# A change to a kernel

A Trainium2 kernel in raw Bass. Each change is traced through the code before it is run; then its result is given, and at the end why.

## The inputs

The reference program's inputs, by name, type and shape:

~~~text
x: float32 [8, 128, 512]
ctx_1024: float32 [8, 2048, 512]
L0_xattn_Wq: float32 [512, 16, 64]
L0_xattn_bq: float32 [16, 64]
L0_xattn_Wk: float32 [512, 16, 64]
L0_xattn_bk: float32 [16, 64]
L0_xattn_Wv: float32 [512, 16, 64]
L0_xattn_bv: float32 [16, 64]
L0_xattn_Wo: float32 [16, 64, 512]
L0_xattn_bo: float32 [512]
L0_attn_Wq: float32 [512, 512]
L0_attn_bq: float32 [512]
L0_attn_Wk: float32 [512, 512]
L0_attn_bk: float32 [512]
L0_attn_Wv: float32 [512, 512]
L0_attn_bv: float32 [512]
L0_attn_Wo: float32 [512, 512]
L0_attn_bo: float32 [512]
L0_ffn_wg: float32 [512, 8]
L0_ffn_W1: float32 [8, 512, 2048]
L0_ffn_b1: float32 [8, 2048]
L0_ffn_W2: float32 [8, 2048, 512]
L0_ffn_b2: float32 [8, 512]
~~~

## The kernel

This version passes the check below. Parts that the changes do not touch are left out, as marked.

~~~python
import concourse.bass as bass
from concourse import mybir
from contextlib import ExitStack
F32 = mybir.dt.float32
F32R = mybir.dt.float32r
I32 = mybir.dt.int32
U32 = mybir.dt.uint32
ALU = mybir.AluOpType
ACT = mybir.ActivationFunctionType
AX = mybir.AxisListType
P = 128
B = 8
D = 512
DT = D // P
TOK = B * P
S = 2048
ST = S // P
XH, DK = 16, 64
XG = 4
NCH = S // 512
EPS = 1e-5
# ... lines 22 to 24 left out
def cross_attention(nc, ctx, wk_split, wv_split, q_split, bk, ident, o_parts, row_scale, used, batches=B):
# ... lines 26 to 30 left out
    def fill_no(m, last=False):
# ... lines 32 to 35 left out
    with es:
        sb = lambda n, s, d: es.enter_context(nc.sbuf_tensor(n, s, d))
        ps = lambda n, s, d: es.enter_context(nc.psum_tensor(n, s, d))
        sem = lambda n: new_semaphore(nc, n, used)
# ... lines 40 to 42 left out
        wk = sb("wk_pairs", [P, 2, 2, DT, P], F32R)
        wv = sb("wv_group", [P, 2, DT, 256], F32R)
# ... lines 45 to 53 left out
        scale = sb("scale", [P, XH], F32)
# ... lines 55 to 82 left out
        def q_load(sp, b, g, i):
            for u in range(2):
                sp.dma_start(q[64 * u:64 * u + 64, i, :, :].bitcast(F32),
                             q_split[bass.ds((4 * g + i) * DK, DK), b, :, :]).then_inc(q_in[i], 16)
        def wv_load(sp, g):
            for n in range(2):
                sp.dma_start(wv[:, n, :, :].bitcast(F32), wv_split[n, :, :, 256 * g:256 * g + 256]).then_inc(wv_in, 16)
        def wk_load(sp, g, p):
            c = 256 * g + 128 * p
            for n in range(2):
                sp.dma_start(wk[:, p, n, :, :].bitcast(F32), wk_split[n, :, :, c:c + P]).then_inc(wk_in[p], 16)
# ... lines 94 to 96 left out
        def _(sp):
            def batch(b, last):
# ... lines 99 to 124 left out
                with nc.allow_non_contiguous_dma(reason="one number per token and head"):
                    sp.dma_start(row_scale[b, :, :], scale[:, :]).then_inc(scale_out, 16)
# ... lines 127 to 155 left out
        def _(pe):
# ... lines 157 to 200 left out
            def transpose(b, h, j):
                pe.wait_ge(exped, 64 * b + 4 * h + j + 1)
                if h or j:
                    pe.wait_ge(pt_lo, 64 * b + 4 * h + j)
                for k in range(4):
                    last = nc.tensor.transpose(pT[:, k, :], probs[:, P * (4 * j + k):P * (4 * j + k) + P], ident[:, :])
                last.then_inc(transposed, 1)
# ... lines 208 to 220 left out
            def batch(b, last):
# ... lines 222 to 245 left out
                weigh(b, XH - 1, 3)
            for u in range(ST):
# ... lines 248 to 250 left out
                else:
                    pe.wait_ge(ctx_in[u], 16)
                    for t in range(DT):
                        last = nc.tensor.transpose(pJ[:, u, P * t:P * t + P], stage[:, u, P * t:P * t + P], ident[:, :])
# ... lines 255 to 265 left out
        def _(act):
            def fill_hi_ctx(no, bk_, u):
                act.wait_ge(filled, no + 1)
                nc.scalar.copy(ctx_hi[:, :, P * u:P * u + P],
                               pJ[:, bk_, :].rearrange("p (t s) -> p t s", t=DT)).then_inc(fill_hi, 1)
            def fill_hi_vk(no, bk_, g, i, j):
                act.wait_ge(filled, no + 1)
                if i < 2:
                    n = 2 * (4 * i + j)
                    nc.scalar.copy(values[:, g % 2, n:n + 2, :, 0:DK],
                                   pJ[:, bk_, :].rearrange("p (s h k) -> p s h k", s=2, h=4)).then_inc(fill_hi, 1)
                    return
                for a in range(2):
                    x = 2 * (i - 2) + a
                    last = nc.scalar.activation(keys[0:DK, x, 512 * j:512 * j + 512], pJ[DK * a:DK * a + DK, bk_, :],
                                                ACT.Identity, bias=bk_sb[:, 4 * g + x:4 * g + x + 1])
                last.then_inc(fill_hi, 1)
            def exp(b, h, c):
# ... lines 284 to 286 left out
                nc.scalar.activation(probs[:, 512 * c:512 * c + 512], pS[:, 512 * c:512 * c + 512], ACT.Exp,
                                     bias=neg_max[:, h % 2:h % 2 + 1],
                                     accum_out=sums[:, h % XH, c:c + 1]).then_inc(exped, 1)
            def copy_o(b, h):
                act.wait_ge(weighed, 64 * b + 4 * h + 4)
                act.wait_ge(o_added, 16 * b + h + 1)
                nc.scalar.copy(o_copy[:, :], pO[:, 0:2 * P]).then_inc(o_copied, 1)
            def batch(b, last):
                for g in range(XG):
                    more = not (last and g == XG - 1)
                    for i in range(4):
                        h = 4 * g + i
                        for j in range(4):
# ... lines 300 to 307 left out
                            nc.scalar.copy(probsT[:, j % 2, :, 0, :], pT[:, :, :]).then_inc(pt_hi, 1)
# ... lines 309 to 321 left out
                copy_o(b, XH - 1)
# ... lines 323 to 335 left out
        def _(dve):
            def fill_lo_ctx(no, bk_, u):
                dve.wait_ge(fill_hi, no + 1)
                nc.vector.tensor_tensor(ctx_lo[:, :, P * u:P * u + P],
                                        pJ[:, bk_, :].rearrange("p (t s) -> p t s", t=DT),
                                        ctx_hi[:, :, P * u:P * u + P].bitcast(F32), ALU.subtract).then_inc(fill_lo, 1)
            def fill_lo_vk(no, bk_, g, i, j):
                dve.wait_ge(fill_hi, no + 1)
                if i < 2:
                    n = 2 * (4 * i + j)
                    nc.vector.tensor_tensor(values[:, g % 2, n:n + 2, :, DK:2 * DK],
                                            pJ[:, bk_, :].rearrange("p (s h k) -> p s h k", s=2, h=4),
                                            values[:, g % 2, n:n + 2, :, 0:DK].bitcast(F32),
                                            ALU.subtract).then_inc(fill_lo, 1)
                    return
                for a in range(2):
                    x = 2 * (i - 2) + a
                    last = nc.vector.scalar_tensor_tensor(
                        out=keys[DK:P, x, 512 * j:512 * j + 512], in0=pJ[DK * a:DK * a + DK, bk_, :],
                        scalar=bk_sb[:, 4 * g + x:4 * g + x + 1],
                        in1=keys[0:DK, x, 512 * j:512 * j + 512].bitcast(F32), op0=ALU.add, op1=ALU.subtract)
# ... lines 357 to 366 left out
            def row_sum(b, h):
# ... lines 368 to 370 left out
                if h == 0:
                    dve.wait_ge(scale_out, 16 * b + 16)
                nc.vector.reciprocal(scale[:, h:h + 1], total[:, h:h + 1]).then_inc(scaled, 1)
            def batch(b, last):
                for g in range(XG):
                    more = not (last and g == XG - 1)
                    for i in range(4):
                        h = 4 * g + i
                        for j in range(4):
                            m = 16 * g + 4 * i + j
                            k = m - FIRST_CTX
                            turn = not last and 0 <= k < ST // 2
                            if turn:
                                fill_lo_ctx(PRO + PER * b + ctx_no(2 * k), ctx_no(2 * k) % 2, 2 * k)
                            dve.wait_ge(pt_hi, 64 * b + 4 * h + j + 1)
                            nc.vector.tensor_tensor(probsT[:, j % 2, :, 1, :], pT[:, :, :],
                                                    probsT[:, j % 2, :, 0, :].bitcast(F32),
                                                    ALU.subtract).then_inc(pt_lo, 1)
                            if turn:
                                fill_lo_ctx(PRO + PER * b + ctx_no(2 * k + 1), ctx_no(2 * k + 1) % 2, 2 * k + 1)
                            if j == 0 and h:
                                add_o(b, h - 1)
                            if j == 0:
                                row_sum(b, h)
                            if j == 1 and (more or i < 3):
                                maxima(b, h + 1)
                            if more:
                                fill_lo_vk(PRO + PER * b + fill_no(m, last), fill_no(m) % 2, (g + 1) % XG, i, j)
                add_o(b, XH - 1)
            dve.sem_inc(o_added, 1)
            dve.sem_inc(o_out[0], 16)
            dve.sem_inc(o_out[1], 16)
            dve.sem_inc(scale_out, 16)
            dve.wait_ge(bias_in, 16)
            for u in range(ST):
                fill_lo_ctx(u, u % 2, u)
            for m in range(16):
                fill_lo_vk(ST + m, m % 2, 0, m // 4, m % 4)
            maxima(0, 0)
            if batches > 1:
                with dve.Fori(0, batches - 1) as b:
                    batch(b, False)
            batch(batches - 1, True)
def chain(eng, done):
    count = [0]
    def step(ins):
        count[0] += 1
        ins.then_inc(done, 1)
        eng.wait_ge(done, count[0])
    return step
def norm_steps(nc, dve, step, x, stats, mv, t):
    step(nc.vector.bn_stats(stats[:, t, :], x[:, t, :]))
    step(nc.vector.bn_aggr(mv[:, t, :], stats[:, t, :]))
def prepare(nc, x, wq, bq, wk, wv, ident, wk_split, wv_split, q_split, used):
    es = ExitStack()
    with es:
# ... lines 427 to 438 stand in the diff
        mv = sb("p_mv", [P, B, 2], F32)
        veps = sb("p_veps", [P, B], F32)
        std = sb("p_std", [P, B], F32)
        rstd = sb("p_rstd", [P, B], F32)
        q32 = sb("p_q32", [P, 2, 512], F32)
# ... lines 444 to 450 stand in the diff
        made = sem("p_made")
        step_done = sem("p_step")
# ... lines 453 to 459 stand in the diff
        q_hi, q_parts = sem("p_qhi"), sem("p_qparts")
        w_hi, w_lo = sem("p_whi"), sem("p_wlo")
# ... lines 462 to 481 stand in the diff
            sp.wait_ge(w_out, 64)
            for n in range(2):
                sp.wait_ge(q_out[n], 16 * 8)
        @block.gpsimd
        def _(pool):
            nc.gpsimd.memset(ident[:, :], 0.0).then_inc(made, 1)
# ... lines 488 to 511 stand in the diff
                    dve.wait_ge(q_out[n % 2], 16 * (n // 2))
                q4 = q32[:, n % 2, :].rearrange("p (b t) -> p b t", b=4)
                nc.vector.tensor_copy(qb[:, n % 2, :, 0, :], q4).then_inc(q_hi, 1)
                dve.wait_ge(q_hi, n + 1)
                nc.vector.tensor_tensor(qb[:, n % 2, :, 1, :], q4, qb[:, n % 2, :, 0, :].bitcast(F32),
# ... lines 517 to 560 stand in the diff
def self_attention(nc, x, xo, x_bv, x_bo, o_parts, row_scale, wq, bq, wk, bk, wv, bv, wo, bo, ident, x1, used):
    es = ExitStack()
    with es:
        sb = lambda n, s, d, e=es: e.enter_context(nc.sbuf_tensor(n, s, d))
        ps = lambda n, s, d, e=es: e.enter_context(nc.psum_tensor(n, s, d))
        sem = lambda n: new_semaphore(nc, n, used)
        BF16 = mybir.dt.bfloat16
        v_sb = sb("s_v", [P, B, D], F32)
        AT = sb("s_AT", [P, NM, P], F32)
        s_ = sb("s_rowsum", [P, NM], F32)
        ls = sb("s_ls", [P, NM], F32)
        NQ = NM // 4
        def four(n):
            return slice(4 * n, 4 * n + 4)
        def over(t, n):
            return t[:, four(n)].unsqueeze(2).to_broadcast([P, 4, P])
        half = ExitStack()
        w_p = sb("s_wp", [P, 3, 2, DT, D], F32R, half)
        q_sb = sb("s_q", [P, DT, TOK], F32, half)
        k_sb = sb("s_k", [P, DT, TOK], F32, half)
        bqk = sb("s_bqk", [P, 2, DT], F32, half)
        bq8 = sb("s_bq8", [P, DT], F32, half)
        bvb = sb("s_bv", [P, D], F32, half)
        mv = sb("s_mv", [P, B, 2], F32, half)
        rstd = sb("s_rstd", [P, B], F32, half)
        with half:
            with ExitStack() as s1:
                xo_sb = sb("a_xo", [P, XH // 2, D], F32, s1)
                ua = sb("a_ua", [P, 2, 2, XH // 2, P], F32, s1)
                us = sb("a_us", [P, XH // 2, P], F32, s1)
                oT = sb("a_oT", [P, 2, XH // 2, P], F32, s1)
                rs = sb("a_rs", [P, B, XH], F32, s1)
                rsx = sb("a_rsx", [P, XH // 2, P], F32, s1)
                xbo = sb("a_xbo", [P, D], F32, s1)
                xbv = sb("a_xbv", [P, XH // 2], F32, s1)
                w_raw = sb("a_w", [P, DT, D], F32, s1)
                stats = sb("a_stats", [P, B, 6], F32, s1)
                veps = sb("a_veps", [P, B], F32, s1)
                std = sb("a_std", [P, B], F32, s1)
                pR = ps("a_pR", [P, 2, 2, 4, P], F32, s1)
                pY = ps("a_pY", [P, 2, D], F32, s1)
                pB = ps("a_pB", [P, D], F32, s1)
                xs_in, xo_in, rs_in, c_in = (sem(n) for n in ("a_xs_in", "a_xo_in", "a_rs_in", "a_c_in"))
                w_in, w_hi, w_lo = sem("a_w_in"), sem("a_w_hi"), sem("a_w_lo")
                u_in = [sem("a_u_in0"), sem("a_u_in1")]
                widened, spread, added, merged = sem("a_widened"), sem("a_spread"), sem("a_added"), sem("a_merged")
                bias_made, bias_ready = sem("a_bias_made"), sem("a_bias_ready")
                projected, xb_done = sem("a_projected"), sem("a_xb")
                step_done, var_ready, std_ready = sem("a_step"), sem("a_var"), sem("a_std")
                x1_done = sem("a_x1")
                block = s1.enter_context(nc.Block())
                @block.sync
                def _(sp):
                    def u_load(b):
                        for n in range(2):
                            for u in range(2):
                                sp.dma_start(ua[DK * u:DK * u + DK, b % 2, n, :, :],
                                             o_parts[b].rearrange("(a u) k t -> u k a t", u=2)[u, DK * n:DK * n + DK, :, :]
# ... lines 619 to 626 left out
                    for out, src in ((xbo, x_bo), (bvb, bv)):
                        sp.dma_start(out[:, :], src.rearrange("(a d) -> a d", a=1).to_broadcast([P, D])).then_inc(c_in, 16)
                    u_load(1)
                    sp.dma_start(x1[:, :, :], x.rearrange("b p d -> p b d")).then_inc(xs_in, 16)
                    for b in range(2, B):
                        sp.wait_ge(added, b - 1)
                        u_load(b)
                        if b % 2 == 0:
                            n = b // 2 - 1
                            if n:
                                sp.wait_ge(w_lo, n)
                            sp.dma_start(w_raw[:, :, :], (wq, wk, wv)[n].rearrange("(t p) d -> p t d", p=P)).then_inc(w_in, 16)
                    sp.wait_ge(w_in, 48)
                @block.tensor
                def _(pe):
                    def spread_scales(b):
# ... lines 643 to 645 left out
                        for a in range(XH // 2):
                            last = nc.tensor.transpose(pR[:, b % 2, a // 4, a % 4, :], rsx[:, a, :], ident[:, :])
# ... lines 648 to 650 left out
                    for a in range(XH // 2):
                        last = nc.tensor.matmul(pB[:, :], xbv[:, a:a + 1].to_broadcast([P, P]), xo_sb[:, a, :],
                                                start=a == 0, stop=a == XH // 2 - 1)
                    last.then_inc(bias_made, 1)
                    for b in range(B):
# ... lines 656 to 660 left out
                        for a in range(XH // 2):
                            last = nc.tensor.matmul(pY[:, b % 2, :], oT[:, b % 2, a, :], xo_sb[:, a, :],
                                                    start=a == 0, stop=a == XH // 2 - 1)
                        last.then_inc(projected, 1)
                @block.gpsimd
                def _(pool):
                    for b in range(B):
# ... lines 668 to 672 left out
                        if b == 0:
                            pool.wait_ge(bias_ready, 1)
                            pool.wait_ge(xs_in, 16)
                        nc.gpsimd.tensor_tensor(x1[:, b, :], x1[:, b, :], xbo[:, :], ALU.add).then_inc(xb_done, 1)
                        if b in (3, 5, 7):
                            n = b // 2 - 1
                            pool.wait_ge(w_hi, n + 1)
                            nc.gpsimd.tensor_tensor(w_p[:, n, 1, :, :], w_raw[:, :, :], w_p[:, n, 0, :, :].bitcast(F32),
                                                    ALU.subtract).then_inc(w_lo, 1)
                @block.vector
                def _(dve):
                    step = chain(dve, step_done)
                    def residual(b):
# ... lines 686 to 689 left out
                        norm_steps(nc, dve, step, x1, stats, mv, b)
                    for b in range(B):
# ... lines 692 to 695 left out
                        nc.vector.tensor_tensor(oT[:, b % 2, :, :], us[:, :, :],
                                                pR[:, b % 2, :, :, :].rearrange("p a b t -> p (a b) t"), ALU.mult).then_inc(merged, 1)
                        if b == 0:
                            dve.wait_ge(c_in, 64)
                            dve.wait_ge(bias_made, 1)
                            nc.vector.tensor_tensor(xbo[:, :], pB[:, :], xbo[:, :], ALU.add).then_inc(bias_ready, 1)
# ... lines 702 to 704 left out
                    nc.vector.tensor_scalar_add(veps[:, :], mv[:, :, 1], EPS).then_inc(var_ready, 1)
                    step(nc.vector.tensor_scalar(bq8[:, :], bqk[:, 0, :], DK ** -0.5, None, ALU.mult))
                    dve.wait_ge(std_ready, 1)
                    step(nc.vector.reciprocal(rstd[:, :], std[:, :]))
                @block.scalar
                def _(act):
                    act.wait_ge(rs_in, 16)
                    for b in range(B):
                        if b:
                            act.wait_ge(spread, b)
                        nc.scalar.copy(rsx[:, :, :].rearrange("p a (u k) -> p (a u) k", u=2),
                                       rs[:, b, :].unsqueeze(2).to_broadcast([P, XH, DK])).then_inc(widened, 1)
                        if b in (3, 5, 7):
                            n = b // 2 - 1
                            act.wait_ge(w_in, 16 * n + 16)
                            nc.scalar.copy(w_p[:, n, 0, :, :], w_raw[:, :, :]).then_inc(w_hi, 1)
                    act.wait_ge(var_ready, 1)
                    nc.scalar.activation(std[:, :], veps[:, :], ACT.Sqrt).then_inc(std_ready, 1)
            with ExitStack() as s2:
                lm = AT
                xn = sb("b_xn", [P, 2, D], F32, s2)
                xT = sb("b_xT", [P, 2, DT, TOK], F32R, s2)
                ex = sb("b_ex", [P, 2, 4, P], F32, s2)
                nm = sb("b_nm", [P, NM], F32, s2)
                pt = ps("b_pt", [P, 2, DT, P], F32, s2)
                pw = ps("b_pw", [P, 2, 512], F32, s2)
                pL = ps("b_pL", [P, 2, 4, P], F32, s2)
                normed, x_turned, x_hi, x_lo = (sem(n) for n in ("b_normed_x", "b_x_turned", "b_x_hi", "b_x_lo"))
                made, qk_out, v_out = sem("b_made"), sem("b_qk_out"), sem("b_v_out")
# ... lines 734 to 738 left out
                def _(pe):
                    def x_turn(t):
                        pe.wait_ge(normed, t + 1)
                        if t >= 2:
                            pe.wait_ge(x_lo, t - 1)
                        for c in range(DT):
                            last = nc.tensor.transpose(pt[:, t % 2, c, :], xn[:, t % 2, P * c:P * c + P], ident[:, :])
                        last.then_inc(x_turned, 1)
                    def queries_keys(n):
                        hf, s, a = n // 8, n // 4 % 2, n % 4
                        pe.wait_ge(x_lo, 4 * hf + 4)
                        if n >= 2:
                            pe.wait_ge(qk_out, n - 1)
                        for t in range(DT):
                            for k, (w, c) in enumerate(((0, 0), (0, 1), (1, 0))):
                                last = nc.tensor.matmul(pw[:, n % 2, :], w_p[:, s, w, t, P * a:P * a + P],
                                                        xT[:, c, t, 512 * hf:512 * hf + 512],
                                                        start=t + k == 0, stop=t == DT - 1 and k == 2)
                        last.then_inc(made, 1)
                    def values(b):
# ... lines 759 to 762 left out
                        for t in range(DT):
                            for k, (c, w) in enumerate(((0, 0), (1, 0), (0, 1))):
                                last = nc.tensor.matmul(pw[:, b % 2, :], xT[:, c, t, P * b:P * b + P], w_p[:, 2, w, t, :],
                                                        start=t + k == 0, stop=t == DT - 1 and k == 2)
                        last.then_inc(made, 1)
                    def score(n):
# ... lines 769 to 772 left out
                        for k in range(4):
                            h = 2 * k + n % 2
                            r = slice(DK * (h % 2), DK * (h % 2) + DK)
# ... lines 776 to 778 left out
                    for t in range(4):
                        x_turn(t)
                    for n in range(8):
                        queries_keys(n)
                        if n < 4:
                            x_turn(4 + n)
# ... lines 785 to 791 left out
                def _(act):
                    def hi(t):
                        act.wait_ge(x_turned, t + 1)
                        nc.scalar.copy(xT[:, 0, :, P * t:P * t + P], pt[:, t % 2, :, :]).then_inc(x_hi, 1)
                    def queries_keys(n):
                        hf, s, a = n // 8, n // 4 % 2, n % 4
                        act.wait_ge(made, n + 1)
                        nc.scalar.activation((q_sb, k_sb)[s][:, a, 512 * hf:512 * hf + 512], pw[:, n % 2, :], ACT.Identity,
                                             bias=bq8[:, a:a + 1] if s == 0 else bqk[:, 1, a:a + 1],
                                             scale=DK ** -0.5 if s == 0 else 1.0).then_inc(qk_out, 1)
# ... lines 802 to 806 left out
                    for t in range(4):
                        hi(t)
# ... lines 809 to 821 left out
                def _(dve):
# ... lines 823 to 830 left out
                    def normalise(t):
                        if t >= 2:
                            dve.wait_ge(x_turned, t - 1)
                        nc.vector.tensor_scalar(xn[:, t % 2, :], x1[:, t, :], mv[:, t, 0:1], rstd[:, t:t + 1],
                                                ALU.subtract, ALU.mult).then_inc(normed, 1)
                    def lo(t):
                        dve.wait_ge(x_hi, t + 1)
                        nc.vector.tensor_tensor(xT[:, 1, :, P * t:P * t + P], pt[:, t % 2, :, :],
                                                xT[:, 0, :, P * t:P * t + P].bitcast(F32), ALU.subtract).then_inc(x_lo, 1)
                    def values(b):
                        dve.wait_ge(made, 16 + b + 1)
# ... lines 842 to 860 left out
        with ExitStack() as s3:
# ... lines 862 to 867 left out
            with ExitStack() as s4:
# ... lines 869 to 874 left out
                normed, turned, maxed, exped = (sem(n) for n in ("c_normed", "c_turned", "c_maxed", "c_exped"))
# ... lines 876 to 885 left out
                def _(sp):
                    sp.dma_start(wo_sb[:, :, :], wo.rearrange("(t p) d -> p t d", p=P)).then_inc(wo_in, 16)
                    sp.dma_start(bo_sb[:, :], bo.rearrange("(a d) -> a d", a=1).to_broadcast([P, D])).then_inc(wo_in, 16)
                @block.gpsimd
                def _(pool):
                    def rows(n):
                        if n >= 2:
                            pool.wait_ge(turned, n - 1)
                        nc.gpsimd.tensor_tensor(la[:, n % 2, :, :], AT[:, four(n), :], over(ls, n), ALU.subtract).then_inc(normed, 1)
                    def t_third(n):
                        pool.wait_ge(t_part2, n + 1)
                        nc.gpsimd.tensor_tensor(at_p[:, 2, four(n), :], rest_t[:, n % 2, :, :], at_p[:, 1, four(n), :],
                                                ALU.subtract).then_inc(t_part3, 1)
                    each_step((rows, 0), (t_third, 3))
                @block.tensor
                def _(pe):
                    def turn(n):
                        pe.wait_ge(normed, n + 1)
# ... lines 904 to 907 left out
                        last.then_inc(turned, 1)
# ... lines 909 to 917 left out
                def _(act):
                    def exp(n):
                        act.wait_ge(maxed, n + 1)
                        for k in range(4):
                            m = 4 * n + k
                            last = nc.scalar.activation(AT[:, m, :], pLT[:, n % 2, k, :], ACT.Exp,
                                                        bias=nm2[:, m:m + 1], accum_out=tot[:, m:m + 1])
                        last.then_inc(exped, 1)
                    def t_first(n):
                        act.wait_ge(exped, n + 1)
                        nc.scalar.copy(at_p[:, 0, four(n), :], AT[:, four(n), :]).then_inc(t_part1, 1)
                    def a_second(n):
                        act.wait_ge(a_rest, n + 1)
                        nc.scalar.copy(a_p[:, 1, four(n), :], rest_a[:, n % 2, :, :]).then_inc(a_part2, 1)
                    def a_first(n):
                        act.wait_ge(a_turned, n + 1)
                        nc.scalar.copy(a_p[:, 0, four(n), :], pA[:, n % 2, :, :]).then_inc(a_part1, 1)
                    each_step((exp, 0), (a_second, 3), (a_first, 1), (t_first, 0))
                @block.vector
                def _(dve):
                    def maxima(n):
                        dve.wait_ge(turned, n + 1)
                        nc.vector.tensor_reduce(nm2[:, four(n)], pLT[:, n % 2, :, :], AX.X, ALU.max, negate=True).then_inc(maxed, 1)
                    def t_second(n):
# ... lines 942 to 944 left out
                        nc.vector.tensor_tensor(rest_t[:, n % 2, :, :], AT[:, four(n), :], at_p[:, 0, four(n), :],
                                                ALU.subtract).then_inc(t_rest, 1)
                        dve.wait_ge(t_rest, n + 1)
                        nc.vector.tensor_copy(at_p[:, 1, four(n), :], rest_t[:, n % 2, :, :]).then_inc(t_part2, 1)
                    def a_remainder(n):
# ... lines 950 to 952 left out
                        nc.vector.tensor_tensor(rest_a[:, n % 2, :, :], pA[:, n % 2, :, :], a_p[:, 0, four(n), :],
                                                ALU.subtract).then_inc(a_rest, 1)
                    def a_third(n):
                        dve.wait_ge(a_part2, n + 1)
                        nc.vector.tensor_tensor(a_p[:, 2, four(n), :], rest_a[:, n % 2, :, :], a_p[:, 1, four(n), :],
                                                ALU.subtract).then_inc(a_part3, 1)
                    each_step((maxima, 0), (a_third, 4), (a_remainder, 2), (t_second, 2))
            with ExitStack() as s5:
# ... lines 961 to 984 left out
                def _(dve):
                    def invert(it, no, g, sums, v32, v_p, ready):
# ... lines 987 to 992 left out
                        nc.vector.reciprocal(v32[:, s], tot[:, s]).then_inc(step_done, 1)
# ... lines 994 to 996 left out
                        nc.vector.tensor_tensor(left[:, s], v32[:, s], v_p[:, s, 0], ALU.subtract).then_inc(step_done, 1)
# ... lines 998 to 1000 left out
                        nc.vector.tensor_tensor(v_p[:, s, 2], left[:, s], v_p[:, s, 1], ALU.subtract).then_inc(ready, 1)
# ... lines 1002 to 1006 left out
                    nc.vector.tensor_tensor(c_p[:, :, 2], left[:, :], c_p[:, :, 1], ALU.subtract).then_inc(c_ready, NG)
# ... lines 1008 to 1012 left out
        with ExitStack() as s6:
# ... lines 1014 to 1017 left out
            pt = ps("d_pt", [P, 2, DT, P], F32, s6)
            pY = ps("d_pY", [P, 2, D], F32, s6)
            weighted, summed, scaled, turned = (sem(n) for n in ("d_weighted", "d_summed", "d_scaled", "d_turned"))
            turned_out, projected, added, biased = (sem(n) for n in ("d_tout", "d_proj", "d_added", "d_biased"))
# ... lines 1022 to 1033 left out
            def _(dve):
                def weight(b):
                    if b >= 2:
                        dve.wait_ge(summed, b - 1)
                    nc.vector.tensor_tensor(by_parity(cv[:, b % 2, :]), by_parity(v_sb[:, b, :]), spread(c32, b),
                                            ALU.mult).then_inc(weighted, 1)
# ... lines 1040 to 1044 left out
                for b in range(B):
# ... lines 1046 to 1048 left out
                    if b >= 2:
                        dve.wait_ge(turned, b - 1)
                    nc.vector.tensor_tensor(by_parity(o[:, b % 2, :]), by_parity(pO[:, b % 2, :]), spread(r32, b),
                                            ALU.mult).then_inc(scaled, 1)
# ... lines 1053 to 1056 left out
            def _(pe):
# ... lines 1058 to 1067 left out
                for b in range(B):
# ... lines 1069 to 1071 left out
                    if b >= 2:
                        pe.wait_ge(turned_out, b - 1)
                    for c in range(DT):
                        last = nc.tensor.transpose(pt[:, b % 2, c, :], o[:, b % 2, P * c:P * c + P], ident[:, :])
                    last.then_inc(turned, 1)
                    pe.wait_ge(turned_out, b + 1)
# ... lines 1078 to 1084 left out
            def _(act):
                for b in range(B):
                    act.wait_ge(turned, b + 1)
                    if b >= 2:
                        act.wait_ge(projected, b - 1)
                    nc.scalar.copy(oT[:, b % 2, :, :], pt[:, b % 2, :, :]).then_inc(turned_out, 1)
# ... lines 1091 to 1096 left out
def experts(nc, x2, wg, w1, b1, w2, b2, ident, buf, ybuf, out, used):
    es = ExitStack()
    with es:
        sb = lambda n, s, d, e=es: e.enter_context(nc.sbuf_tensor(n, s, d))
        ps = lambda n, s, d, e=es: e.enter_context(nc.psum_tensor(n, s, d))
        sem = lambda n: new_semaphore(nc, n, used)
        raw1 = sb("e_raw1", [P, 2, DT, 512], F32)
        raw2 = sb("e_raw2", [P, 2, 4, D], F32)
        w_in = [[sem(f"e_w{a}_in{n}") for n in range(2)] for a in (1, 2)]
# ... lines 1106 to 1111 left out
        def w1_load(eng, e, c):
            eng.dma_start(raw1[:, c % 2, :, :], w1[e].rearrange("(t p) f -> p t f", p=P)[:, :, 512 * c:512 * c + 512]
                          ).then_inc(w_in[0][c % 2], 16)
        def w2_load(eng, e, c):
            eng.dma_start(raw2[:, c % 2, :, :], w2[e].rearrange("(c t p) d -> p c t d", p=P, c=FC)[:, c, :, :]
                          ).then_inc(w_in[1][c % 2], 16)
        with ExitStack() as s1:
            xn = sb("g_xn", [P, B, D], F32, s1)
            xT = sb("g_xT", [P, 2, DT, P], F32, s1)
# ... lines 1121 to 1124 left out
            stats = sb("g_stats", [P, B, 6], F32, s1)
            mv = sb("g_mv", [P, B, 2], F32, s1)
            veps = sb("g_veps", [P, B], F32, s1)
            std = sb("g_std", [P, B], F32, s1)
            rstd = sb("g_rstd", [P, B], F32, s1)
# ... lines 1130 to 1147 left out
            pt = ps("g_pt", [P, 2, DT, P], F32, s1)
# ... lines 1149 to 1153 left out
            step_done, var_ready, std_ready = sem("g_step"), sem("g_var"), sem("g_std")
            normed, turned, turned_out, gated = (sem(n) for n in ("g_normed", "g_turned", "g_tout", "g_gated"))
# ... lines 1156 to 1176 left out
            def _(pool):
# ... lines 1178 to 1188 left out
                for t in range(B):
                    nc.gpsimd.indirect_dma_start(buf[:, :], bass.IndirectOffsetOnAxis(ap=slot[:, t:t + 1], axis=0),
                                                 xn[:, t, :], None).then_inc(sent, 16)
                pool.wait_ge(sent, 16 * B)
            @block.vector
            def _(dve):
# ... lines 1195 to 1198 left out
                nc.vector.tensor_scalar_add(veps[:, :], mv[:, :, 1], EPS).then_inc(var_ready, 1)
                dve.wait_ge(std_ready, 1)
                step(nc.vector.reciprocal(rstd[:, :], std[:, :]))
                for t in range(B):
                    nc.vector.tensor_scalar(xn[:, t, :], x2[:, t, :], mv[:, t, 0:1], rstd[:, t:t + 1],
                                            ALU.subtract, ALU.mult).then_inc(normed, 1)
# ... lines 1205 to 1208 left out
                nc.vector.tensor_tensor(lm[:, :, :], pg[:, :, :], over(mx), ALU.subtract).then_inc(shifted, 1)
# ... lines 1210 to 1236 left out
                nc.vector.tensor_tensor(weight[:, :], prob[:, :], valid[:, :], ALU.mult).then_inc(placed, 1)
            @block.scalar
            def _(act):
                act.wait_ge(var_ready, 1)
                nc.scalar.activation(std[:, :], veps[:, :], ACT.Sqrt).then_inc(std_ready, 1)
                for t in range(B):
                    act.wait_ge(turned, t + 1)
                    if t >= 2:
                        act.wait_ge(gated, t - 1)
                    nc.scalar.copy(xT[:, t % 2, :, :], pt[:, t % 2, :, :]).then_inc(turned_out, 1)
                act.wait_ge(b1_turned, 1)
                nc.scalar.copy(b1T[:, :], pb[:, 0:P]).then_inc(turned_out, 1)
                nc.scalar.copy(b2T[:, :], pb[:, P:P + E * DT]).then_inc(turned_out, 1)
# ... lines 1250 to 1252 left out
            def _(pe):
                pe.wait_ge(c_in, 48)
                def gate(t):
                    pe.wait_ge(turned_out, t + 1)
# ... lines 1257 to 1260 left out
                for t in range(B):
                    pe.wait_ge(normed, t + 1)
                    if t >= 2:
                        pe.wait_ge(turned_out, t - 1)
                    for c in range(DT):
                        last = nc.tensor.transpose(pt[:, t % 2, c, :], xn[:, t, P * c:P * c + P], ident[:, :])
                    last.then_inc(turned, 1)
# ... lines 1268 to 1271 left out
                nc.tensor.transpose(pb[:, P:P + E * DT], b2r[:, :], ident[0:E * DT, 0:E * DT]).then_inc(b1_turned, 1)
# ... lines 1273 to 1278 left out
        with ExitStack() as s2:
            NF = F // P
# ... lines 1281 to 1295 left out
            w_hi = [sem("f_w1_hi"), sem("f_w2_hi")]
            w_lo = [sem("f_w1_lo"), sem("f_w2_lo")]
            xt, x_hi, x_lo = sem("f_xt"), sem("f_x_hi"), sem("f_x_lo")
# ... lines 1299 to 1305 left out
            def lo_ready(eng, e, c):
                if c < 2:
                    eng.wait_ge(w_lo[1], 2 * e + c + 1)
# ... lines 1309 to 1318 left out
            def _(sp):
# ... lines 1320 to 1327 left out
                def body(e, first, final):
# ... lines 1329 to 1333 left out
                    if not final:
                        for c in range(2):
                            sp.wait_ge(w_lo[0], PAIRS * e + 2 * c + 6)
# ... lines 1337 to 1340 left out
                        for c in range(2):
                            sp.wait_ge(w_lo[0], PAIRS * e + PAIRS + 2 * c + 2)
# ... lines 1343 to 1347 left out
                for c in range(2):
                    sp.wait_ge(w_lo[0], 2 * c + 2)
# ... lines 1350 to 1357 left out
            def _(pe):
# ... lines 1359 to 1373 left out
                def body(e, first, final):
                    pe.wait_ge(x_lo, e + 1)
                    for n in range(PAIRS):
                        pe.wait_ge(w_lo[0], PAIRS * e + n + 1)
# ... lines 1378 to 1382 left out
                        for t in range(2):
                            f = 2 * n + t
                            for k in range(DT):
                                cols = slice(P * (f % 4), P * (f % 4) + P)
# ... lines 1387 to 1394 left out
                    for c in range(FC):
                        lo_ready(pe, e, c)
                        pe.wait_ge(h_lo, PAIRS * e + 2 * c + 4)
                        for d in range(DT):
                            if c == 0 and d % 2 == 0:
                                pe.wait_ge(up_sum, PAIRS * e + PAIRS - 1 + d // 2)
                            for k in range(4):
                                cols = slice(P * d, P * d + P)
# ... lines 1403 to 1410 left out
            def _(act):
                def split1(e, n, used):
                    c, cols = n // 2, slice(2 * P * (n % 2), 2 * P * (n % 2) + 2 * P)
                    act.wait_ge(w_in[0][c % 2], 16 * (2 * e + c // 2 + 1))
                    if used is not None:
                        act.wait_ge(up, used)
                    nc.scalar.copy(w1p[:, c % 2, 0, :, cols], raw1[:, c % 2, :, cols]).then_inc(w_hi[0], 1)
                def split2(e, c, used):
                    act.wait_ge(w_in[1][c % 2], 16 * (2 * e + c // 2 + 1))
                    if used is not None:
                        act.wait_ge(down, used)
                    nc.scalar.copy(w2p[:, c, 0, :, :], raw2[:, c % 2, :, :]).then_inc(w_hi[1], 1)
                def rows_hi(e):
                    act.wait_ge(xt, e + 1)
                    nc.scalar.copy(xe[:, :, 0, 0:CAP], ph[:, :, 0:CAP]).then_inc(x_hi, 1)
                def results_out(e):
                    act.wait_ge(y_back, e + 1)
                    act.wait_ge(y_out, 32 * e + 32)
                    nc.scalar.copy(y[:, 0, :], py[:, 2, :]).then_inc(y_first, 1)
                def body(e, first, final):
                    for n in range(PAIRS + 1):
                        if n < PAIRS:
                            act.wait_ge(up, PAIRS * e + n + 1)
                            nc.scalar.copy(mixed[:, n % 2, :, :], up_banks(n)[:, :, CAPP:2 * CAPP]).then_inc(up_mixed, 1)
                        if n == 0 and not first:
                            results_out(e - 1)
                        if n:
# ... lines 1438 to 1441 left out
                            for t in range(2):
                                last = nc.scalar.activation(h32[:, m % 2, t, :], pre[:, m % 2, t, :], ACT.Gelu,
                                                            bias=b1T[:, bass.ds(e * NF + 2 * m + t, 1)])
# ... lines 1445 to 1456 left out
                    for d in range(DT):
                        last = nc.scalar.activation(ymix[:, d, :], py[:, d, CAPP:2 * CAPP], ACT.Identity,
                                                    bias=b2T[:, bass.ds(e * DT + d, 1)])
# ... lines 1460 to 1469 left out
            def _(pool):
                def body(e, first, final):
                    for c in range(2, FC):
                        pool.wait_ge(w_hi[1], FC * e + c + 1)
                        nc.gpsimd.tensor_tensor(w2p[:, c, 1, :, :], raw2[:, c % 2, :, :],
                                                w2p[:, c, 0, :, :].bitcast(F32), ALU.subtract).then_inc(w2_late, 1)
                each_expert(pool, body)
            @block.vector
            def _(dve):
                def split1(e, n):
                    c, cols = n // 2, slice(2 * P * (n % 2), 2 * P * (n % 2) + 2 * P)
# ... lines 1481 to 1556 left out
def perceiver(nc, x, ctx_1024, xWq, xbq, xWk, xbk, xWv, xbv, xWo, xbo, aWq, abq, aWk, abk, aWv, abv, aWo, abo,
              wg, W1, b1, W2, b2, out):
    scratch = lambda name, shape: nc.dram_tensor(name, shape, F32, kind="Internal").ap()
    wk_split = scratch("wk_split", [2, P, DT, XH * DK])
    wv_split = scratch("wv_split", [2, P, DT, XH * DK])
# ... lines 1562 to 1567 left out
    with nc.sbuf_tensor("ident", [P, P], F32) as ident:
        prepare(nc, x, xWq, xbq, xWk, xWv, ident, wk_split, wv_split, q_split, used)
        cross_attention(nc, ctx_1024, wk_split, wv_split, q_split, xbk, ident, o_parts, row_scale, used)
        with nc.sbuf_tensor("x12", [P, B, D], F32) as x12:
# ... lines 1572 to 1593 left out
~~~

## The check

Each version is built for the chip and then run in the instruction-level simulator with its race detector on. The run must end, and the outputs must be finite and agree with the reference within bounds. A version can fail by a data race, a semaphore race, a deadlock, NaN or inf, wrong values, a read of memory that it has not written, or a refusal by the build. The simulator fills memory that was never written with NaN and refuses most reads of bytes that still belong to an earlier tile.

## Change 1, to the kernel above

~~~diff
--- before.py
+++ after.py
@@ -427,12 +427,13 @@
         sb = lambda n, s, d: es.enter_context(nc.sbuf_tensor(n, s, d))
         ps = lambda n, s, d: es.enter_context(nc.psum_tensor(n, s, d))
         sem = lambda n: new_semaphore(nc, n, used)
+        WX = XH * DK
         xs = sb("p_x", [P, B, D], F32)
-        xn = sb("p_xn", [P, B, D], F32)
-        xT = sb("p_xT", [P, DT, TOK], F32)
-        wq_sb = sb("p_wq", [P, DT, XH * DK], F32)
-        w_sb = sb("p_w", [P, 2, DT, XH * DK], F32)
-        w_part = sb("p_wpart", [P, 2, DT, XH * DK], F32R)
+        xn = sb("p_xn", [P, 2, D], F32)
+        xT = sb("p_xT", [P, 2, DT, TOK], F32R)
+        raw = sb("p_raw", [P, 2, DT, WX], F32)
+        wq_p = sb("p_wqp", [P, 2, DT, WX], F32R)
+        w_p = sb("p_wp", [P, 2, 2, DT, WX], F32R)
         bq_sb = sb("p_bq", [P, XH // 2], F32)
         bq8 = sb("p_bq8", [P, XH // 2], F32)
         stats = sb("p_stats", [P, B, 6], F32)
@@ -444,7 +445,8 @@
         qb = sb("p_qb", [P, 2, 4, 2, P], F32R)
         pt = ps("p_pt", [P, 2, 512], F32)
         pq = ps("p_pq", [P, 4, 512], F32)
-        x_in, wq_in, bq_in = sem("p_x_in"), sem("p_wq_in"), sem("p_bq_in")
+        x_in = [sem("p_x_in0"), sem("p_x_in1")]
+        wq_in, bq_in = sem("p_wq_in"), sem("p_bq_in")
         w_in = [sem("p_w_in0"), sem("p_w_in1")]
         w_out = sem("p_w_out")
         q_out = [sem("p_q_out0"), sem("p_q_out1")]
@@ -453,7 +455,8 @@
         var_ready, std_ready = sem("p_var"), sem("p_std_ready")
         normed = sem("p_normed")
         turned = sem("p_turned")
-        turned_out = sem("p_turned_out")
+        x_hi, x_lo = sem("p_x_hi"), sem("p_x_lo")
+        wq_hi, wq_lo = sem("p_wq_hi"), sem("p_wq_lo")
         bias_ready = sem("p_bias8")
         q_done = sem("p_qdone")
         q_copied = sem("p_qcopied")
@@ -462,20 +465,16 @@
         block = es.enter_context(nc.Block())
         @block.sync
         def _(sp):
-            sp.dma_start(xs[:, :, :], x.rearrange("b p d -> p b d")).then_inc(x_in, 16)
+            for hf in range(2):
+                sp.dma_start(xs[:, 4 * hf:4 * hf + 4, :], x[4 * hf:4 * hf + 4].rearrange("b p d -> p b d")).then_inc(x_in[hf], 16)
             with nc.allow_non_contiguous_dma(reason="the bias, once"):
                 sp.dma_start(bq_sb[:, :], bq.rearrange("(a u) k -> (u k) a", u=2)).then_inc(bq_in, 16)
-            sp.dma_start(wq_sb[:, :, :], wq.rearrange("(t p) h k -> p t (h k)", p=P)).then_inc(wq_in, 16)
-            for n, w in enumerate((wk, wv)):
-                sp.dma_start(w_sb[:, n, :, :], w.rearrange("(t p) h k -> p t (h k)", p=P)).then_inc(w_in[n], 16)
-            for n, out in enumerate((wk_split, wv_split)):
-                sp.wait_ge(w_lo, n + 1)
-                sp.dma_start(out[0], w_part[:, 0, :, :].bitcast(F32)).then_inc(w_out, 16)
-                sp.dma_start(out[1], w_part[:, 1, :, :].bitcast(F32)).then_inc(w_out, 16)
-                if n == 0:
-                    continue
+            sp.dma_start(raw[:, 0, :, :], wq.rearrange("(t p) h k -> p t (h k)", p=P)).then_inc(wq_in, 16)
+            sp.dma_start(raw[:, 1, :, :], wk.rearrange("(t p) h k -> p t (h k)", p=P)).then_inc(w_in[0], 16)
+            sp.wait_ge(wq_lo, 2)
+            sp.dma_start(raw[:, 0, :, :], wv.rearrange("(t p) h k -> p t (h k)", p=P)).then_inc(w_in[1], 16)
             for n in range(16):
-                pair, half = n // 2, n % 2
+                half, pair = n // 8, n % 8
                 sp.wait_ge(q_parts, n + 1)
                 sp.dma_start(q_split[P * pair:P * pair + P, 4 * half:4 * half + 4, :, :],
                              qb[:, n % 2, :, :, :].bitcast(F32)).then_inc(q_out[n % 2], 16)
@@ -488,24 +487,51 @@
             pool.wait_ge(made, 1)
             nc.gpsimd.affine_select(out=ident[:, :], in_=ident[:, :], compare_op=ALU.not_equal, fill=1.0,
                                     base=0, pattern=[[-1, P]], channel_multiplier=1).then_inc(made, 1)
+            for n, out in enumerate((wk_split, wv_split)):
+                pool.wait_ge(w_hi, n + 1)
+                nc.gpsimd.tensor_tensor(w_p[:, n, 1, :, :], raw[:, 1 - n, :, :], w_p[:, n, 0, :, :].bitcast(F32),
+                                        ALU.subtract).then_inc(w_lo, 1)
+                pool.wait_ge(w_lo, n + 1)
+                for k in range(2):
+                    pool.dma_start(out[k], w_p[:, n, k, :, :].bitcast(F32)).then_inc(w_out, 16)
         @block.vector
         def _(dve):
             step = chain(dve, step_done)
-            dve.wait_ge(x_in, 16)
+            def halves(t):
+                return slice(4 * t, 4 * t + 4)
+            def normalise(t):
+                if t >= 2:
+                    dve.wait_ge(turned, t - 1)
+                nc.vector.tensor_scalar(xn[:, t % 2, :], xs[:, t, :], mv[:, t, 0:1], rstd[:, t:t + 1],
+                                        ALU.subtract, ALU.mult).then_inc(normed, 1)
+            def lo(t):
+                dve.wait_ge(x_hi, t + 1)
+                nc.vector.tensor_tensor(xT[:, 1, :, P * t:P * t + P], pt[:, t % 2, :].rearrange("p (c s) -> p c s", c=DT),
+                                        xT[:, 0, :, P * t:P * t + P].bitcast(F32), ALU.subtract).then_inc(x_lo, 1)
+            def weights_lo(c):
+                dve.wait_ge(wq_hi, c + 1)
+                cols = slice(512 * c, 512 * c + 512)
+                nc.vector.tensor_tensor(wq_p[:, 1, :, cols], raw[:, 0, :, cols], wq_p[:, 0, :, cols].bitcast(F32),
+                                        ALU.subtract).then_inc(wq_lo, 1)
+            for hf in range(2):
+                dve.wait_ge(x_in[hf], 16)
+                for t in range(4):
+                    norm_steps(nc, dve, step, xs, stats, mv, 4 * hf + t)
+                nc.vector.tensor_scalar_add(veps[:, halves(hf)], mv[:, halves(hf), 1], EPS).then_inc(var_ready, 1)
+            for hf in range(2):
+                dve.wait_ge(std_ready, hf + 1)
+                step(nc.vector.reciprocal(rstd[:, halves(hf)], std[:, halves(hf)]))
+            normalise(0)
+            normalise(1)
+            weights_lo(0)
             for t in range(B):
-                norm_steps(nc, dve, step, xs, stats, mv, t)
-            nc.vector.tensor_scalar_add(veps[:, :], mv[:, :, 1], EPS).then_inc(var_ready, 1)
-            dve.wait_ge(std_ready, 1)
-            step(nc.vector.reciprocal(rstd[:, :], std[:, :]))
-            for t in range(B):
-                nc.vector.tensor_scalar(xn[:, t, :], xs[:, t, :], mv[:, t, 0:1], rstd[:, t:t + 1],
-                                        ALU.subtract, ALU.mult).then_inc(normed, 1)
-            dve.wait_ge(bq_in, 16)
-            nc.vector.tensor_scalar(bq8[:, :], bq_sb[:, :], DK ** -0.5, None, ALU.mult).then_inc(bias_ready, 1)
-            for n in range(2):
-                dve.wait_ge(w_hi, n + 1)
-                nc.vector.tensor_tensor(w_part[:, 1, :, :], w_sb[:, n, :, :], w_part[:, 0, :, :].bitcast(F32),
-                                        ALU.subtract).then_inc(w_lo, 1)
+                lo(t)
+                if t + 2 < B:
+                    normalise(t + 2)
+                if t == 3:
+                    dve.wait_ge(bq_in, 16)
+                    nc.vector.tensor_scalar(bq8[:, :], bq_sb[:, :], DK ** -0.5, None, ALU.mult).then_inc(bias_ready, 1)
+                    weights_lo(1)
             for n in range(16):
                 dve.wait_ge(q_copied, n + 1)
                 if n >= 2:
@@ -517,44 +543,60 @@
                                         ALU.subtract).then_inc(q_parts, 1)
         @block.scalar
         def _(act):
-            act.wait_ge(var_ready, 1)
-            nc.scalar.activation(std[:, :], veps[:, :], ACT.Sqrt).then_inc(std_ready, 1)
-            for t in range(B):
+            def hi(t):
                 act.wait_ge(turned, t + 1)
-                nc.scalar.copy(xT[:, :, P * t:P * t + P],
-                               pt[:, t % 2, :].rearrange("p (c s) -> p c s", c=DT)).then_inc(turned_out, 1)
-            act.wait_ge(w_in[0], 16)
-            nc.scalar.copy(w_part[:, 0, :, :], w_sb[:, 0, :, :]).then_inc(w_hi, 1)
-            act.wait_ge(w_in[1], 16)
-            act.wait_ge(w_out, 32)
-            nc.scalar.copy(w_part[:, 0, :, :], w_sb[:, 1, :, :]).then_inc(w_hi, 1)
-            act.wait_ge(bias_ready, 1)
+                nc.scalar.copy(xT[:, 0, :, P * t:P * t + P], pt[:, t % 2, :].rearrange("p (c s) -> p c s", c=DT)).then_inc(x_hi, 1)
+            def weights_hi(c):
+                act.wait_ge(wq_in, 16)
+                cols = slice(512 * c, 512 * c + 512)
+                nc.scalar.copy(wq_p[:, 0, :, cols], raw[:, 0, :, cols]).then_inc(wq_hi, 1)
+            for hf in range(2):
+                act.wait_ge(var_ready, hf + 1)
+                nc.scalar.activation(std[:, 4 * hf:4 * hf + 4], veps[:, 4 * hf:4 * hf + 4], ACT.Sqrt).then_inc(std_ready, 1)
+            weights_hi(0)
+            for t in range(4):
+                hi(t)
+            weights_hi(1)
             for n in range(16):
+                if n < 4:
+                    hi(4 + n)
+                if n in (4, 8):
+                    k = n // 4 - 1
+                    act.wait_ge(w_in[k], 16)
+                    nc.scalar.copy(w_p[:, k, 0, :, :], raw[:, 1 - k, :, :]).then_inc(w_hi, 1)
+                if n == 0:
+                    act.wait_ge(bias_ready, 1)
                 act.wait_ge(q_done, n + 1)
                 if n >= 2:
                     act.wait_ge(q_parts, n - 1)
                 nc.scalar.activation(q32[:, n % 2, :], pq[:, n % 4, :], ACT.Identity,
-                                     bias=bq8[:, n // 2:n // 2 + 1], scale=DK ** -0.5).then_inc(q_copied, 1)
+                                     bias=bq8[:, n % 8:n % 8 + 1], scale=DK ** -0.5).then_inc(q_copied, 1)
         @block.tensor
         def _(pe):
-            pe.wait_ge(made, 2)
-            for t in range(B):
+            def x_turn(t):
                 pe.wait_ge(normed, t + 1)
                 if t >= 2:
-                    pe.wait_ge(turned_out, t - 1)
+                    pe.wait_ge(x_lo, t - 1)
                 for c in range(DT):
-                    last = nc.tensor.transpose(pt[:, t % 2, P * c:P * c + P], xn[:, t, P * c:P * c + P], ident[:, :])
+                    last = nc.tensor.transpose(pt[:, t % 2, P * c:P * c + P], xn[:, t % 2, P * c:P * c + P], ident[:, :])
                 last.then_inc(turned, 1)
-            pe.wait_ge(wq_in, 16)
-            pe.wait_ge(turned_out, B)
+            pe.wait_ge(made, 2)
+            for t in range(6):
+                x_turn(t)
             for n in range(16):
-                pair, half = n // 2, n % 2
+                half, pair = n // 8, n % 8
+                pe.wait_ge(wq_lo, pair // 4 + 1)
+                pe.wait_ge(x_lo, 4 * half + 4)
                 if n >= 4:
                     pe.wait_ge(q_copied, n - 3)
                 for t in range(DT):
-                    last = nc.tensor.matmul(pq[:, n % 4, :], wq_sb[:, t, P * pair:P * pair + P],
-                                            xT[:, t, 512 * half:512 * half + 512], start=t == 0, stop=t == DT - 1)
+                    for k, (w, c) in enumerate(((0, 0), (0, 1), (1, 0))):
+                        last = nc.tensor.matmul(pq[:, n % 4, :], wq_p[:, w, t, P * pair:P * pair + P],
+                                                xT[:, c, t, 512 * half:512 * half + 512],
+                                                start=t + k == 0, stop=t == DT - 1 and k == 2)
                 last.then_inc(q_done, 1)
+                if n < 2:
+                    x_turn(6 + n)
 SH = 8
 NM = B * SH
 ITERS = 20
~~~

### Trace

1. The diff, hunk by hunk.
 - Buffers: `xn` shrinks to 2 slots, `xT` becomes a F32R hi/lo pair, and `raw`, `wq_p` and `w_p` replace `wq_sb`, `w_sb` and `w_part`.
 - Semaphores: `x_in` becomes two; `x_hi`, `x_lo`, `wq_hi`, `wq_lo` replace `turned_out`.
 - SP: x comes in two halves, wq goes to `raw[:, 0]`, wk to `raw[:, 1]`, wv to `raw[:, 0]` after `wq_lo` 2. The split stores leave this queue, and q stores go half-major.
 - Pool: computes the low parts of wk and wv and issues their stores.
 - DVE: two-half statistics, then `normalise`, `lo`, `weights_lo` interleaved, then the 16 q splits.
 - ACT: `hi(0..3)` first, `hi(4 + n)` inside the q loop at n < 4, weight copies at n = 4 and 8.
 - PE: `x_turn(0..5)`, then 16 groups of 12 matmuls, with `x_turn(6)` and `x_turn(7)` after n = 0 and 1.

2. Space. `xs` 16 KiB, `xn` 4, `xT` 32, `raw` 32, `wq_p` 32, `w_p` 64, `q32` 4, `qb` 8: 192 KiB, plus under 2 KiB for the small tensors and `ident`. The Trainium skill's SBUF page gives about 208 KiB usable, so more than 5 KiB remains. PSUM: `pt` 2 banks and `pq` 4 banks, unchanged.

3. x loads and statistics. `dve.wait_ge(x_in[hf], 16)` precedes the reads of tokens 4hf to 4hf+3, each half with its own semaphore. `chain` waits after `bn_aggr`, so `mv` is complete before `tensor_scalar_add`. ACT waits for `var_ready` hf+1 and writes four columns of `std`; DVE waits for `std_ready` hf+1, and the chained reciprocal completes before `normalise(0)`. This closes.

4. `raw[:, 0]` reuse. Does the wv load overwrite wq too early? ACT reads columns 0..511 and 512..1023 before `wq_hi` 1 and 2; `weights_lo` waits for those counts and then increments `wq_lo`; SP waits for `wq_lo` 2. All four reads are ordered before the load. ACT's `raw[:, 1 - k]` picks slot 1 (wk) for k = 0 and slot 0 (wv) for k = 1, and waits for `w_in[k]`. Pool uses the same index after `w_hi` n+1.

5. Pool work. `tensor_tensor` has only SBUF operands, so the no-PSUM rule is met. `pool.wait_ge(w_lo, n + 1)` precedes the stores; the high part is ordered by `w_hi`. Source is bitcast to F32, so no cast is asked for. Four stores give 64 on `w_out`, the value SP waits for. Fine.

6. `pt` and `xn` slots. t = 2: `normalise(2)` waits for `turned` 1, and `x_turn(2)` waits for `x_lo` 1, reached after `hi(0)` and `lo(0)`. `lo(t)` waits for `x_hi` t+1, so ACT and DVE never share a bank at once; `hi(t+1)` is on the other bank. No collision.

7. Now the cross-engine progress, as a question: does the new interleaving on ACT fit the DVE order? Early trips first. DVE runs `normalise(0)`, `normalise(1)`, `weights_lo(0)`; ACT runs `weights_hi(0)`. Trips t = 0..3 pair `hi(t)` with `lo(t)`, giving `x_lo` 4 and `normed` 6. ACT's `weights_hi(1)` gives `wq_hi` 2, and DVE's t = 3 trip reaches `bias_ready` 1 and `wq_lo` 2. PE finishes `x_turn(5)` with `turned` 6.

8. ACT n = 0. `hi(4)` has `turned` 5, so `x_hi` becomes 5. `bias_ready` 1 is there. PE n = 0 has `wq_lo` 1 and `x_lo` 4, giving `q_done` 1. ACT writes `q32[:, 0]`, `q_copied` 1. DVE does `lo(4)` and `normalise(6)`: `x_lo` 5, `normed` 7. PE does `x_turn(6)`: `turned` 7.

9. ACT n = 1. `hi(5)` gives `x_hi` 6. PE n = 1 gives `q_done` 2; ACT copies, `q_copied` 2. DVE does `lo(5)` (`x_lo` 6) and `normalise(7)` (`turned` 6 is met, `normed` 8). PE does `x_turn(7)`: `turned` 8, then n = 2: `q_done` 3. PE n = 3 follows with `q_done` 4, as `x_lo` 4 suffices.

10. ACT n = 2. `hi(6)` has `turned` 7, so `x_hi` becomes 7. DVE does `lo(6)`: `x_lo` 7. ACT passes `act.wait_ge(q_done, n + 1)` at 3 and meets `if n >= 2: act.wait_ge(q_parts, n - 1)`, which needs `q_parts` 1.

11. Who raises `q_parts`? Only the DVE line `ALU.subtract).then_inc(q_parts, 1)` in `for n in range(16)`, which stands after the whole `for t in range(B)` loop. DVE has one trip left, t = 7, starting with `lo(7)`: `dve.wait_ge(x_hi, t + 1)`, that is 8. The eighth increment of `x_hi` is `hi(7)`, from `if n < 4: hi(4 + n)` at n = 3, later on the ACT queue than the blocked wait. So ACT waits for DVE's q split 0, and DVE waits for ACT's `hi(7)`.

12. Could another order free it? Both waits sit in fixed program order, and neither semaphore has another source: `x_hi` is incremented only in `hi`, and `q_parts` only in the q split. No timing of DMAs or PE changes this. PE then passes n = 4 only if `q_copied` is 1 (it is) and n = 5 at 2, then stops in n = 6 on `q_copied` 3; from n = 8 it would also need `x_lo` 8. SP waits for `q_parts` 1, and Pool for `w_hi` 1, due only at ACT n = 4.

13. Other places. `bq8[:, n % 8]` matches `pair`, and the q store's `half, pair = n // 8, n % 8` matches PE's. The product terms hi·hi, hi·lo, lo·hi are consistent, with one start and one stop per bank. None of these fails earlier.

14. Weighing: races, space and operands close on the lines quoted. The cycle of step 11 is met on every schedule, in the first block, before any output is written. The forecast is a hang, with ACT at n = 2 on `q_parts` and DVE at t = 7 on `x_hi`.

Verdict before the run: it deadlocks (chance of passing: 2 in 100).

### Result

The version deadlocked.

~~~text
DeadlockException: Deadlock detected!
simulate(): machine quiescent with 37 timeline(s) still parked — deadlock:
  core 0 I-102: parked on SemWait { wait: SyncWait { sync_type: semaphore, id: 124, ant_name: Some("p_whi"), wait_mode: sem_ge_imm, wait_value: Some(1), wait_reg: None }, receive_overhead_ns: 35 }
  core 0 I-190: parked on SemWait { wait: SyncWait { sync_type: semaphore, id: 115, ant_name: Some("p_x_hi"), wait_mode: sem_ge_imm, wait_value: Some(8), wait_reg: None }, receive_overhead_ns: 7 }
  core 0 I-300: parked on SemWait { wait: SyncWait { sync_type: semaphore, id: 123, ant_name: Some("p_qparts"), wait_mode: sem_ge_imm, wait_value: Some(1), wait_reg: None }, receive_overhead_ns: 8 }
[cut]
~~~

## Trying a fix

Step 11 found it: I-190 is `lo(7)` waiting for `p_x_hi` 8, I-300 is ACT at n = 2 waiting for `p_qparts` 1; Pool's I-102 on `p_whi` 1 follows. `hi(7)` must precede ACT's first `q_parts` wait. PE already supplies `turned` 8 without that wait.

~~~diff
--- before.py
+++ after.py
@@ -559,6 +559,8 @@
             weights_hi(1)
             for n in range(16):
-                if n < 4:
+                if n < 3:
                     hi(4 + n)
+                if n == 2:
+                    hi(7)
                 if n in (4, 8):
                     k = n // 4 - 1
~~~

At n = 2 ACT has issued `hi(5)`, so DVE reaches `x_lo` 6 and `normed` 8, and PE runs `x_turn(7)` after group 1, which needs no later ACT work. `hi(7)` then frees DVE for q split 0, and `q_parts` 1 arrives. The order of the `hi` calls and all counts stay the same, and no memory is added. The remaining risk is a second fault past n = 2, in the late weight copies or the left-out q lines; it looks small. Chance of passing: 92 in 100.

The patched version passed the check.

The run confirms that issuing `hi(7)` before ACT's first reached `q_parts` wait frees both queues; the patched version was not run on a chip. It cures the fault. It adds no dependence on PE for ACT's q copy at n = 2: that copy already waits for `q_done` 3, which PE raises after `x_turn(7)`. "`hi(7)` must precede ACT's first `q_parts` wait" is too strong: DVE could instead do q split 0 before `lo(7)`.

## Why change 1 failed

On a queue that runs in order, an increment has to stand ahead of every wait on that queue that can pass only after it. Before the change ACT finished all eight `xT` copies before its q loop, and DVE did not wait for them, so q split 0 depended on no later ACT work. A chip would hang too (not run): the Trainium skill's page on debugging hangs lists an unsatisfiable set of semaphore waits as a usual cause.

The trace in hindsight. The forecast was right, and steps 10 and 11 decided it. The counts that lead there, `x_lo` 4 and `normed` 6 before the loop and `q_copied` 2 at the stop, hold. Step 12 asks whether another order frees the cycle; the fixed program order and the single source of each semaphore answer it, and the simulator found the machine quiescent. The race and space checks of steps 2 to 6 concern code that stays in the patched version, which passed.

To carry over. When a producer's last calls are interleaved into a loop that also waits on a consumer's later loop, compare the trip of the last call with the trip of the first such wait, and their order where the trips are equal: here n = 3 against n = 2.
